# A change to a kernel

A Trainium2 kernel in Tile for eight cores. Each change is traced through the code before it is run; then its result is given, and at the end why.

## The inputs

From the reference program:

~~~python
kernel_name = 'mk_cond_seq_d1_seqx_r4_5a38b0'
_drawn_inputs = setup_float32
def setup_float32(seed: int=0):
    np.random.seed(seed)
    _w = jnp.asarray
    def _rec_inputs():
        import jax
        import jax.numpy as jnp
        _rk = jax.random.key(0)
        x = -0.0003929 + 0.9999 * jax.random.normal(jax.random.fold_in(_rk, 1), (16, 256, 256), jnp.float32)
        _lenS = 256 - jax.random.randint(jax.random.fold_in(_rk, 7), (16,), 0, max(1, 256 // 4) + 1, jnp.int32)
        _lenS2 = 256 - jax.random.randint(jax.random.fold_in(_rk, 8), (16,), 0, max(1, 256 // 4) + 1, jnp.int32)
        cond_256 = -0.0209273 + 1.04763 * jax.random.normal(jax.random.fold_in(_rk, 11), (16, 64), jnp.float32)
        return (x, cond_256)
    x, cond_256 = _rec_inputs()
    def _L0_cond_setup():
        import jax, jax.numpy as jnp
        import numpy as np
        EPS = 1e-06
        def act_quant(x):
            scale = 127.0 / jnp.clip(jnp.max(jnp.abs(x), axis=-1, keepdims=True), 1e-05, None)
            return jnp.clip(jnp.round(x * scale), -128.0, 127.0) / scale
        def weight_quant(w):
            scale = 1.0 / jnp.clip(jnp.mean(jnp.abs(w)), 1e-05, None)
            return jnp.clip(jnp.round(w * scale), -1.0, 1.0) / scale
        key = jax.random.key(0)
        k0, k1, k2, k3, k4 = jax.random.split(key, 5)
        B, S, D, FF, C = (4, 1024, 256, 1024, 64)
        return {'x': jax.random.normal(k0, (B, S, D), jnp.float32), 'cond': jax.random.normal(k1, (B, C), jnp.float32), 'norm_w': jax.random.normal(k2, (D, C), jnp.float32) * 0.02, 'up_w': jax.random.normal(k3, (2 * FF, D), jnp.float32) * 0.02, 'down_w': jax.random.normal(k4, (D, FF), jnp.float32) * 0.02}
    _L0_cond_all = _L0_cond_setup()
    _L0_cond_in = {k: v for k, v in _L0_cond_all.items() if k in ('norm_w', 'up_w', 'down_w')}
    del _L0_cond_all
    return {'x': x, 'cond_256': cond_256, 'L0_cond_norm_w': _L0_cond_in['norm_w'], 'L0_cond_up_w': _L0_cond_in['up_w'], 'L0_cond_down_w': _L0_cond_in['down_w']}
def setup_float32(seed=0):
    import zlib
    import numpy as np
    out = dict(_drawn_inputs(seed))
    spreads = {}
    factors = {'cond_256': 8.0, 'L0_cond_norm_w': 8.0}
    for name, (base, spread) in spreads.items():
        noise = np.random.default_rng([zlib.crc32(name.encode()), seed]).standard_normal(out[name].shape)
        drawn = base * np.exp(spread * noise) if base else spread * noise
        out[name] = jnp.asarray(drawn.astype(out[name].dtype))
    for name, factor in factors.items():
        out[name] = (out[name] * factor).astype(out[name].dtype)
    return out
def setup_inputs():
    return {k: jnp.asarray(v).astype(jnp.bfloat16) for k, v in setup_float32(0).items()}
~~~

## The kernel

This version passes the check below.

~~~python
import contextlib
import concourse.bass as bass
import concourse.tile as tile
from concourse import mybir
from concourse.libnrt import PhysicalAddress, logical_to_physical_core_id
from concourse.masks import make_identity
from concourse.replica_groups import get_dma_mask_from_physical
BF16 = mybir.dt.bfloat16
FP16 = mybir.dt.float16
FP32 = mybir.dt.float32
ACT = mybir.ActivationFunctionType
ALU = mybir.AluOpType
AX = mybir.AxisListType
CORES = 8
NT = 4
OFF = 1536.0
def input_shard_spec():
    eight = ("core_a", "core_b", "hbm")
    return {"x": (eight, None, None), "cond_256": (eight, None)}
def kernel(tc, ins, outs):
    nc = tc.nc
    E = mybir.EngineType
    x, cond = ins["x"], ins["cond_256"]
    norm_w, up_w, down_w = ins["L0_cond_norm_w"], ins["L0_cond_up_w"], ins["L0_cond_down_w"]
    out_v = outs[0][:, :, :].rearrange("(r b) (p k) d -> b k p r d", r=CORES, p=128)
    with (
        tc.sbuf_pool(name="const", bufs=1) as cp,
        tc.sbuf_pool(name="work", bufs=1) as wp,
        tc.psum_pool(name="pt", bufs=2) as pt,
        tc.psum_pool(name="pu", bufs=4) as pu,
        tc.psum_pool(name="py", bufs=2) as py,
        contextlib.ExitStack() as stack,
    ):
        def const(name, shape, dt=FP32):
            return cp.tile([128] + shape, dt, name=name)
        groups = [((1, 4), (4, 8))] * (NT - 1) + [((1, 4), (4, 6), (6, 8))]
        slot = {(j, g): i for i, (j, g) in enumerate((j, g) for j in range(NT) for g in groups[j])}
        recv = {
            (j, (lo, hi)): const(f"recv{j}{lo}", [hi - lo, 256], BF16) for j, (lo, hi) in slot
        }
        shared = {key: r[:] for key, r in recv.items()}
        own = [const(f"own{b}", [2, 256], BF16) for b in range(2)]
        out_sb = [own[j // 2][:, j % 2, :] for j in range(NT)]
        x_sb = const("x_sb", [2, 2, 256], BF16)
        nw_sb = const("nw_sb", [2, 64], BF16)
        cd_sb = const("cd_sb", [2, 64], BF16)
        upT = {f0: const(f"upT{f0}", [2, 512], BF16) for f0 in (0, 4, 8, 12)}
        dnT = const("dnT", [8, 256], BF16)
        zero = const("zero", [512], BF16)
        id_b = const("id_b", [128], BF16)
        ones = const("ones", [128])
        nhalf = const("nhalf", [1])
        noff = const("noff", [1])
        warm = const("warm", [1])
        prod = const("prod", [64])
        sc = {(dt, b): const(f"sc{dt}{b}", [1]) for dt in range(2) for b in range(2)}
        hT = {(dt, b): const(f"hT{dt}{b}", [2, 128], BF16) for dt in range(2) for b in range(2)}
        ssq = [const(f"ssq{j}", [1]) for j in range(NT)]
        junk = const("junk", [256], BF16)
        ms = [const(f"ms{j}", [1]) for j in range(NT)]
        rstd = [const(f"rstd{j}", [2]) for j in range(2)]
        fl2 = [const(f"fl{b}", [2]) for b in range(2)]
        fl = [fl2[j // 2][:, j % 2 : j % 2 + 1] for j in range(NT)]
        cap = [const(f"cap{j}", [1]) for j in range(NT)]
        vs = {(3, 0): const("vs30", [512])}
        asum = const("asum", [1])
        absw = [const(f"absw{h}", [4, 256], BF16) for h in range(2)]
        ones_b = const("ones_b", [1], BF16)
        mean = const("mean", [1])
        wsc = const("wsc", [1])
        ta = [const(f"ta{h}", [4, 256], FP16) for h in range(2)]
        wqT = [const(f"wqT{h}", [4, 256], FP16) for h in range(2)]
        id_h = const("id_h", [128], FP16)
        cut = (2, 3)
        hq = [const(f"hq{j}", [1025 + (j in cut)], BF16) for j in range(NT)]
        sq = [const(f"sq{j}", [1]) for j in range(NT)]
        qo = [const(f"qo{j}", [1024], FP16) for j in range(NT)]
        bm = [const(f"bm{j}", [1]) for j in range(NT)]
        rr = const("rr", [1])
        dx = const("dx", [128], BF16)
        rb = [const(f"rb{j}", [1]) for j in range(NT)]
        u2 = [const(f"u{b}", [2]) for b in range(2)]
        u = [u2[j // 2][:, j % 2 : j % 2 + 1] for j in range(NT)]
        inv = [const(f"inv{j}", [1]) for j in range(NT)]
        qT = [[const(f"qT{j}{h}", [4, 128], FP16) for h in range(2)] for j in range(NT)]
        psx, pvg, gg, psy = {}, {}, {}, {}
        def load_up(f0):
            nc.sync.dma_start_transpose(upT[f0][:], up_w[f0 * 128 : f0 * 128 + 512, :])
        def load_dn():
            nc.sync.dma_start_transpose(dnT[:], down_w[:, :])
        def warm_mm(n):
            pw = py.tile([128, 512], FP32, name="pw", tag="y")
            for _ in range(n):
                nc.tensor.matmul(pw[:], zero[:, 0:128], zero[:], start=True, stop=True)
        def square(j):
            nc.scalar.activation(
                junk[:], x_sb[:, j // 2, j % 2, :], ACT.Square, accum_out=ssq[j][:]
            )
        in_t = ((2, 0, "g"), (2, 0, "v"), (0, 1, "v"), (1, 1, "v"))
        def up_half(j, ch, which):
            pool, tag = (pt, "t") if (j, ch, which) in in_t else (pu, "u")
            ps = pool.tile([128, 512], FP32, name="p" + which, tag=tag)
            pvg[j, ch, which] = ps
            f0 = 4 * ch + (8 if which == "g" else 0)
            for dt in range(2):
                nc.tensor.matmul(
                    ps[:], hT[dt, j // 2][:, j % 2, :], upT[f0][:, dt, :],
                    start=dt == 0, stop=dt == 1,
                )
        def up_first(which):
            f0 = 8 if which == "g" else 0
            for i in range(2):
                pool, tag = (pu, "u") if which == "g" else (py, "y")
                ps = pool.tile([128, 256], FP32, name="p" + which, tag=tag)
                pvg[0, i, which, 0] = ps
                for dt in range(2):
                    nc.tensor.matmul(
                        ps[:], hT[dt, 0][:, 0, :], upT[f0][:, dt, i * 256 : i * 256 + 256],
                        start=dt == 0, stop=dt == 1,
                    )
        def gelu_first(i):
            g = wp.tile([128, 256], FP32, name="g", tag=f"g00{i}")
            gg[0, i, 0] = g
            nc.scalar.activation(g[:], pvg[0, i, "g", 0][:], ACT.Gelu, scale=rstd[0][:, 0:1])
        def mult_first(i):
            nc.vector.tensor_tensor(
                hq[0][:, i * 256 : i * 256 + 256], pvg[0, i, "v", 0][:], gg[0, i, 0][:], ALU.mult
            )
        def up_mm(j, ch):
            up_half(j, ch, "g")
            up_half(j, ch, "v")
        def gelu(j, ch):
            g = wp.tile([128, 512], vs[j, ch].dtype if (j, ch) in vs else FP32, name="g", tag=f"g{j}{ch}")
            gg[j, ch] = g
            nc.scalar.activation(g[:], pvg[j, ch, "g"][:], ACT.Gelu, scale=rstd[j // 2][:, j % 2 : j % 2 + 1])
        def mult(j, ch):
            v = vs[j, ch] if (j, ch) in vs else pvg[j, ch, "v"]
            nc.vector.tensor_tensor(
                hq[j][:, ch * 512 : (ch + 1) * 512], v[:], gg[j, ch][:], ALU.mult
            )
        def copy_v(j, ch):
            nc.scalar.activation(vs[j, ch][:], pvg[j, ch, "v"][:], ACT.Copy)
        def mult_p(j, ch):
            nc.gpsimd.tensor_tensor(
                hq[j][:, ch * 512 : (ch + 1) * 512], vs[j, ch][:], gg[j, ch][:], ALU.mult
            )
        def absmax(j, ch, part=0):
            width = 256 if j in cut else 512
            with nc.allow_low_precision(reason="a maximum of bf16 values is a bf16 value"):
                nc.vector.tensor_reduce(
                    bm[j][:] if ch else hq[j][:, 1024 + part : 1025 + part],
                    hq[j][:, 512:] if ch else hq[j][:, part * 256 : part * 256 + width],
                    AX.X, ALU.max, apply_absolute_value=True,
                )
        def s_rcp(j):
            nc.vector.reciprocal(rb[j][:], bm[j][:])
        def s_s(j, eng=nc.vector):
            eng.tensor_scalar(sq[j][:], rb[j][:], 127.0, cap[j][:], ALU.mult, ALU.min)
        def s_inv(j):
            nc.vector.scalar_tensor_tensor(
                inv[j][:], bm[j][:], fl[j][:], u[j][:], ALU.max, ALU.mult
            )
        def quant(j, h, eng):
            cols = slice(h * 512, (h + 1) * 512)
            eng.tensor_scalar(qo[j][:, cols], hq[j][:, cols], sq[j][:], OFF, ALU.mult, ALU.add)
        def trans_q(j, h):
            pool, tag = (pt, "t") if j < 2 else (pu, "u")
            pq = pool.tile([128, 4, 128], FP32, name="pq", tag=tag)
            for k in range(4):
                f = h * 4 + k
                nc.tensor.matmul(
                    pq[:, k, :], qo[j][:, f * 128 : (f + 1) * 128], id_h[:],
                    start=True, stop=True,
                )
            return pq
        def evac_a(j, h, pq, lo=0, hi=4):
            nc.scalar.activation(qT[j][h][:, lo:hi, :], pq[:, lo:hi, :], ACT.Copy, bias=-OFF)
        def evac_v(j, h, pq, lo=0, hi=4):
            nc.vector.tensor_scalar_add(qT[j][h][:, lo:hi, :], pq[:, lo:hi, :], -OFF)
        started = set()
        def y_mm(j, lhsT, rhs, stop):
            if j not in started:
                psy[j] = py.tile([128, 256], FP32, name="ps_y", tag="y")
            nc.tensor.matmul(psy[j][:], lhsT, rhs, start=j not in started, stop=stop)
            started.add(j)
        def y_half(j, h, stop=False, ks=range(4)):
            for k in ks:
                y_mm(j, qT[j][h][:, k, :], wqT[h][:, k, :], stop and k == 3)
        def fin(j):
            nc.vector.scalar_tensor_tensor(
                out_sb[j][:], psy[j][:], inv[j][:], x_sb[:, j // 2, j % 2, :], ALU.mult, ALU.add
            )
        def mk_u(j):
            if j == 1:
                nc.vector.tensor_scalar(u[j][:], fl[j][:], wsc[:], 1e5, ALU.mult, ALU.mult)
            else:
                nc.vector.tensor_scalar(
                    u[j][:], rstd[j // 2][:, j % 2 : j % 2 + 1], mean[:], 1 / 127.0, ALU.mult, ALU.mult
                )
        def s_r():
            nc.vector.tensor_tensor(rr[:].bitcast(BF16)[:, 1:2], sq[1][:], u[1][:], ALU.mult)
        def s_rinv():
            nc.vector.reciprocal(inv[1][:], rr[:])
        def mk_dx():
            nc.gpsimd.tensor_scalar(dx[:], id_b[:], rr[:], 1.0, ALU.mult, ALU.mult)
        def y_x(j, stop=False):
            y_mm(j, dx[:], x_sb[:, j // 2, j % 2, :], stop)
        def fin_a(j):
            nc.scalar.activation(own[j // 2][:, j % 2, :], psy[j][:], ACT.Copy, scale=inv[j][:])
        def mk_rstd(j):
            nc.vector.tensor_scalar(ms[j][:], ssq[j][:], 1.0 / 256.0, 1e-6, ALU.mult, ALU.add)
            nc.gpsimd.tensor_tensor(rstd[j // 2][:, j % 2 : j % 2 + 1], ms[j][:], nhalf[:], ALU.pow)
        def mk_floor(j):
            nc.gpsimd.tensor_scalar(
                fl[j][:], ms[j][:], rstd[j // 2][:, j % 2 : j % 2 + 1], 1e-5, ALU.mult, ALU.mult
            )
        def mk_cap(j):
            nc.gpsimd.tensor_scalar(
                cap[j][:], rstd[j // 2][:, j % 2 : j % 2 + 1], 127e5, 1.0, ALU.mult, ALU.mult
            )
        def scale_col(dt, b):
            nc.vector.tensor_tensor_reduce(
                prod[:], nw_sb[:, dt, :], cd_sb[:, b, :], 1.0, 1.0, ALU.mult, ALU.add,
                sc[dt, b][:],
            )
        def scale_x(dt, b):
            nc.vector.tensor_scalar_mul(hT[dt, b][:], psx[b][:, dt], sc[dt, b][:])
        def trans_x(b):
            ps = pt.tile([128, 2, 2, 128], BF16, name="psx", tag="t")
            psx[b] = ps
            for dt in range(2):
                for k in range(2):
                    nc.tensor.transpose(
                        ps[:, dt, k, :], x_sb[:, b, k, dt * 128 : (dt + 1) * 128], id_b[:]
                    )
        def abs_dve(h):
            nc.vector.tensor_scalar(
                absw[h][:].bitcast(mybir.dt.uint32),
                dnT[:, 4 * h : 4 * h + 4, :].bitcast(mybir.dt.uint32),
                0x7FFF7FFF, None, ALU.bitwise_and,
            )
        def abs_pe():
            ps = py.tile([128, 1], FP32, name="ps_a", tag="y")
            for i in range(16):
                c = i % 2 * 128
                nc.tensor.matmul(
                    ps[:], absw[i // 8][:, i // 2 % 4, c : c + 128], ones_b[:],
                    start=i == 0, stop=i == 15,
                )
            return ps
        def mean_abs(ps):
            nc.vector.tensor_copy(out=asum[:], in_=ps[:])
            ps_m = py.tile([128, 1], FP32, name="ps_m", tag="y")
            nc.tensor.matmul(ps_m[:], ones[:], asum[:], start=True, stop=True)
            return ps_m
        def mk_mean(ps_m):
            nc.vector.tensor_scalar(mean[:], ps_m[:], 1.0 / 262144.0, 1e-5, ALU.mult, ALU.max)
        def mk_wsc():
            nc.vector.reciprocal(wsc[:], mean[:])
        def ternary_a(h, eng):
            eng.tensor_scalar(
                ta[h][:], dnT[:, h * 4 : h * 4 + 4, :], wsc[:], OFF, ALU.mult, ALU.add
            )
        def ternary_b(h):
            nc.scalar.activation(wqT[h][:], ta[h][:], ACT.Sign, bias=noff[:])
        def gather(j):
            for arm in tc.SwitchCoreId([E.Pool, E.SP], n=128):
                base = arm.logical - arm.logical % 8
                rank = arm.logical % 8
                phys = [
                    logical_to_physical_core_id(base + r, arm.node_id_4, trn_type="TRN2")
                    for r in range(8)
                ]
                masks = [get_dma_mask_from_physical(p, phys[0]) for p in phys]
                if rank == 0:
                    if j == 0:
                        cc.wait_entry_barrier(synchronizes=list(shared.values()))
                    b, k = j // 2, j % 2
                    if k == 1:
                        nc.gpsimd.dma_start(out=out_v[b, :, :, 0, :].rearrange("k p d -> p k d"), in_=own[b][:])
                    for lo, hi in groups[j]:
                        recvd = recv[j, (lo, hi)]
                        inc = sum(m.bit_count() for m in masks[lo:hi])
                        cc.wait_inc(cc.sems[slot[j, (lo, hi)]], inc, acquire=[shared[j, (lo, hi)]])
                        nc.sync.dma_start(
                            out=out_v[b, k, :, lo:hi, :], in_=recvd[:]
                        )
                else:
                    pa = PhysicalAddress.from_phys(phys[0], node_id=arm.node_id_4)
                    to = next(g for g in groups[j] if g[0] <= rank < g[1])
                    cc.remote_dma(
                        recv[j, to][:, rank - to[0], :], out_sb[j][:],
                        remote_sem=cc.sems[slot[j, to]], pid=pa.pnc, routing_id=pa.rid,
                        dma_engine_mask=masks[rank], local_sem=cc.sems[len(slot)],
                    )
                    if j == NT - 1:
                        cc.wait_inc(
                            cc.sems[len(slot)], NT * masks[rank].bit_count(),
                            acquire_for_writing=[o[:] for o in out_sb], block_collective=True,
                        )
        with tc.manual_schedule(engines={E.PE, E.Activation, E.DVE, E.SP, E.Pool}):
            nc.sync.dma_start(
                out=x_sb[:], in_=x[:, :, :].rearrange("b (p k) d -> p b k d", p=128)
            )
            nc.scalar.dma_start(out=cd_sb[:], in_=cond[:, :].partition_broadcast(128))
            nc.gpsimd.dma_start(out=nw_sb[:], in_=norm_w[:, :].rearrange("(t p) c -> p t c", p=128))
            load_up(8)
            load_up(0)
            load_dn()
            load_up(12)
            load_up(4)
            nc.vector.memzero(zero[:])
            nc.vector.memset(warm[:], 0.0)
            nc.scalar.activation(warm[:], warm[:], ACT.Gelu)
            make_identity(nc, id_b[:])
            nc.vector.memset(nhalf[:], -0.5)
            nc.vector.memset(ones_b[:], 1.0)
            nc.vector.memset(rr[:], 0.0)
            nc.vector.memset(noff[:], -OFF)
            nc.vector.memset(ones[:], 1.0)
            nc.vector.tensor_copy(out=id_h[:], in_=id_b[:])
            warm_mm(5)
            trans_x(0)
            trans_x(1)
            warm_mm(1)
            square(0)
            scale_col(0, 0)
            mk_rstd(0)
            scale_col(1, 0)
            scale_x(0, 0)
            scale_x(1, 0)
            square(1)
            mk_rstd(1)
            scale_col(0, 1)
            scale_col(1, 1)
            scale_x(0, 1)
            scale_x(1, 1)
            square(2)
            mk_rstd(2)
            square(3)
            mk_rstd(3)
            up_first("g")
            gelu_first(0)
            gelu_first(1)
            up_first("v")
            mult_first(0)
            mult_first(1)
            up_mm(1, 0)
            gelu(1, 0)
            up_mm(2, 0)
            gelu(2, 0)
            absmax(0, 0)
            mult(1, 0)
            up_mm(3, 0)
            gelu(3, 0)
            for j in range(4):
                mk_floor(j)
            for j in range(4):
                mk_cap(j)
            abs_dve(0)
            abs_dve(1)
            mult(2, 0)
            copy_v(3, 0)
            mult_p(3, 0)
            ps_a = abs_pe()
            up_half(0, 1, "g")
            gelu(0, 1)
            ps_m = mean_abs(ps_a)
            absmax(1, 0)
            mk_mean(ps_m)
            up_half(0, 1, "v")
            up_half(1, 1, "g")
            gelu(1, 1)
            up_half(2, 1, "g")
            up_half(1, 1, "v")
            up_half(2, 1, "v")
            absmax(2, 0, 0)
            mk_wsc()
            ternary_a(0, nc.gpsimd)
            mult(0, 1)
            ternary_a(1, nc.gpsimd)
            cc = stack.enter_context(
                tc.collective(
                    replica_groups=[list(range(CORES))],
                    shared_outs=list(shared.values()),
                    sems=len(slot) + 1,
                )
            )
            gelu(2, 1)
            ternary_b(0)
            ternary_b(1)
            absmax(0, 1)
            mk_u(0)
            s_rcp(0)
            absmax(2, 0, 1)
            s_s(0)
            mult(1, 1)
            quant(0, 0, nc.gpsimd)
            quant(0, 1, nc.gpsimd)
            absmax(1, 1)
            mk_u(1)
            s_rcp(1)
            s_s(1, nc.gpsimd)
            mult(2, 1)
            absmax(3, 0, 0)
            absmax(2, 1)
            s_r()
            s_rcp(2)
            absmax(3, 0, 1)
            s_inv(0)
            s_rinv()
            up_mm(3, 1)
            pq = [trans_q(0, 0), trans_q(0, 1)]
            evac_a(0, 0, pq[0])
            evac_a(0, 1, pq[1])
            y_half(0, 0)
            gelu(3, 1)
            quant(1, 0, nc.gpsimd)
            quant(1, 1, nc.gpsimd)
            s_s(2, nc.gpsimd)
            quant(2, 0, nc.gpsimd)
            mk_dx()
            quant(2, 1, nc.gpsimd)
            pq10 = trans_q(1, 0)
            evac_a(1, 0, pq10)
            y_half(0, 1, True)
            pq11 = trans_q(1, 1)
            evac_a(1, 1, pq11)
            mult(3, 1)
            fin(0)
            gather(0)
            absmax(3, 1)
            y_half(1, 0)
            pq20 = trans_q(2, 0)
            y_half(1, 1)
            y_x(1, True)
            pq21 = trans_q(2, 1)
            evac_a(2, 0, pq20)
            fin_a(1)
            gather(1)
            evac_a(2, 1, pq21)
            mk_u(2)
            s_rcp(3)
            mk_u(3)
            s_s(3)
            s_inv(2)
            quant(3, 0, nc.vector)
            quant(3, 1, nc.vector)
            s_inv(3)
            y_half(2, 0)
            pq = [trans_q(3, 0), trans_q(3, 1)]
            y_half(2, 1, True)
            evac_a(3, 0, pq[0], 0, 2)
            evac_a(3, 0, pq[0], 2, 4)
            evac_v(3, 1, pq[1])
            fin(2)
            gather(2)
            y_half(3, 0)
            y_half(3, 1, True)
            fin(3)
            gather(3)
~~~

## The check

Each version is built for the chip and then run in the instruction-level simulator with its race detector on. The run must end, and the outputs must be finite and agree with the reference within bounds. A version can fail by a data race, a semaphore race, a deadlock, NaN or inf, wrong values, a read of memory that it has not written, or a refusal by the build. The simulator fills memory that was never written with NaN and refuses most reads of bytes that still belong to an earlier tile. Tile gives a tile its slot at its first write; tiles of one tag take their slots in the order in which the code first writes them, while other ready work may be reordered; a deadlock over slots is found when the kernel is built.

## Change 1, to the kernel above

~~~diff
--- before.py
+++ after.py
@@ -97,16 +97,19 @@
                 junk[:], x_sb[:, j // 2, j % 2, :], ACT.Square, accum_out=ssq[j][:]
             )
         in_t = ((2, 0, "g"), (2, 0, "v"), (0, 1, "v"), (1, 1, "v"))
-        def up_half(j, ch, which):
+        def up_half(j, ch, which, dts=(0, 1)):
+            f0 = 4 * ch + (8 if which == "g" else 0)
+            if dts[0] == 0:
+                up_tile(j, ch, which)
+            for dt in dts:
+                nc.tensor.matmul(
+                    pvg[j, ch, which][:], hT[dt, j // 2][:, j % 2, :], upT[f0][:, dt, :],
+                    start=dt == 0, stop=dt == 1,
+                )
+        def up_tile(j, ch, which):
             pool, tag = (pt, "t") if (j, ch, which) in in_t else (pu, "u")
             ps = pool.tile([128, 512], FP32, name="p" + which, tag=tag)
             pvg[j, ch, which] = ps
-            f0 = 4 * ch + (8 if which == "g" else 0)
-            for dt in range(2):
-                nc.tensor.matmul(
-                    ps[:], hT[dt, j // 2][:, j % 2, :], upT[f0][:, dt, :],
-                    start=dt == 0, stop=dt == 1,
-                )
         def up_first(which):
             f0 = 8 if which == "g" else 0
             for i in range(2):
@@ -248,8 +251,9 @@
                     start=i == 0, stop=i == 15,
                 )
             return ps
-        def mean_abs(ps):
+        def mk_asum(ps):
             nc.vector.tensor_copy(out=asum[:], in_=ps[:])
+        def mean_abs():
             ps_m = py.tile([128, 1], FP32, name="ps_m", tag="y")
             nc.tensor.matmul(ps_m[:], ones[:], asum[:], start=True, stop=True)
             return ps_m
@@ -365,11 +369,13 @@
             ps_a = abs_pe()
             up_half(0, 1, "g")
             gelu(0, 1)
-            ps_m = mean_abs(ps_a)
+            mk_asum(ps_a)
+            up_half(1, 1, "g", (0,))
+            ps_m = mean_abs()
             absmax(1, 0)
             mk_mean(ps_m)
             up_half(0, 1, "v")
-            up_half(1, 1, "g")
+            up_half(1, 1, "g", (1,))
             gelu(1, 1)
             up_half(2, 1, "g")
             up_half(1, 1, "v")
@@ -377,7 +383,9 @@
             absmax(2, 0, 0)
             mk_wsc()
             ternary_a(0, nc.gpsimd)
+            mk_u(3)
             mult(0, 1)
+            mk_u(2)
             ternary_a(1, nc.gpsimd)
             cc = stack.enter_context(
                 tc.collective(
@@ -397,6 +405,7 @@
             mult(1, 1)
             quant(0, 0, nc.gpsimd)
             quant(0, 1, nc.gpsimd)
+            s_inv(0)
             absmax(1, 1)
             mk_u(1)
             s_rcp(1)
@@ -407,8 +416,6 @@
             s_r()
             s_rcp(2)
             absmax(3, 0, 1)
-            s_inv(0)
-            s_rinv()
             up_mm(3, 1)
             pq = [trans_q(0, 0), trans_q(0, 1)]
             evac_a(0, 0, pq[0])
@@ -422,7 +429,8 @@
             mk_dx()
             quant(2, 1, nc.gpsimd)
             pq10 = trans_q(1, 0)
-            evac_a(1, 0, pq10)
+            evac_a(1, 0, pq10, 0, 2)
+            evac_a(1, 0, pq10, 2, 4)
             y_half(0, 1, True)
             pq11 = trans_q(1, 1)
             evac_a(1, 1, pq11)
@@ -430,6 +438,7 @@
             fin(0)
             gather(0)
             absmax(3, 1)
+            s_rinv()
             y_half(1, 0)
             pq20 = trans_q(2, 0)
             y_half(1, 1)
@@ -439,14 +448,12 @@
             fin_a(1)
             gather(1)
             evac_a(2, 1, pq21)
-            mk_u(2)
             s_rcp(3)
-            mk_u(3)
+            s_inv(2)
             s_s(3)
-            s_inv(2)
+            s_inv(3)
             quant(3, 0, nc.vector)
             quant(3, 1, nc.vector)
-            s_inv(3)
             y_half(2, 0)
             pq = [trans_q(3, 0), trans_q(3, 1)]
             y_half(2, 1, True)
~~~

### Trace

1. Hunks in the diff's order:
   - `up_half` gains `dts`. The allocation moves to `up_tile`, which fills `pvg[j, ch, which]` only if `dts[0] == 0`.
   - `mean_abs` is split into `mk_asum` (DVE copy from PSUM) and a PE matmul into a tag "y" tile.
   - `up_half(1, 1, "g", (0,))` is issued between `mk_asum` and `mean_abs`. Its dt=1 half stays where the whole call was.
   - `mk_u(3)` and `mk_u(2)` move up, around `mult(0, 1)`.
   - `s_inv(0)` moves up, behind the quants of tile 0.
   - `s_inv(0)` and `s_rinv()` leave the place before `up_mm(3, 1)`.
   - `evac_a(1, 0, pq10)` becomes two halves, 0:2 and 2:4.
   - `s_rinv()` now follows `absmax(3, 1)`.
   - Tail: the `mk_u` calls go, and `s_inv(2)` and `s_inv(3)` surround `s_s(3)`, ahead of `quant(3, ...)`.

2. The split `up_half`: is every default call unchanged? With `dts=(0, 1)`, `dts[0]` is 0, so `up_tile` runs and two matmuls follow with start/stop of True/False and False/True. The call `(0,)` allocates and issues start=True, stop=False. The call `(1,)` does not allocate, finds `pvg[1, 1, "g"]` and issues start=False, stop=True. `up_tile` is defined after `up_half` but before any call, so the name resolves. Both halves use f0 = 4 + 8 = 12, hence `upT[12]`, and the operands `hT[0, 0]` and `hT[1, 0]`, written by `scale_x(0, 0)` and `scale_x(1, 0)`. `load_up(12)` already feeds `up_half(0, 1, "g")`, issued just before.

3. The open accumulation group: can another matmul clear its bits? Between the halves PE issues the `ps_m` matmul (tag "y") and two matmuls of `up_half(0, 1, "v")` (in `in_t`, tag "t"). The Trainium skill's PSUM page states that a first matmul clears the bits of its own 2 KiB bank in the written quadrants. The [128, 512] FP32 tile of (1, 1, "g") fills 512 × 4 = 2048 bytes, one bank. The other tiles come from different pools and each is padded to a bank. The dt=1 matmul therefore adds to intact bits. `gelu(1, 1)` is still after it, so no partial sum is read.

4. Slots of tag "u" (four). First writes in order: 1, 2 = the two `up_first("g")` tiles; 3 = g(1,0); 4 = v(1,0); 5 = g(3,0); 6 = v(3,0); 7 = g(0,1); 8 = g(1,1); 9 = g(2,1); 10 = v(2,1); 11, 12 = g and v of (3,1); then the four `pq` tiles of j = 2, 3. The order is as before; only the position of 8 on PE changed. Could tile 8 now wait on something behind it? With slots in turn it takes tile 4's slot, freed by `mult(1, 0)`, which stands on DVE before `abs_dve(0)`. PE already needed `abs_dve` for `abs_pe`. `gelu(1, 0)` for tile 3's slot and `copy_v(3, 0)` are also earlier in ACT's order. No wait points forward.

5. Slots of tags "y" and "t". In "y" the order stays the two `pw` tiles, the two `up_first("v")` tiles, `ps_a`, `ps_m`, then psy 0 to 3. `ps_m` takes the slot of the second "v" tile, released by `mult_first(1)`, long before. In "t" (0,1,"v") reuses the bank of (2,0,"g"), whose reader `gelu(2, 0)` is earlier, and (1,1,"v") reuses (2,0,"v"), read by `mult(2, 0)`. Neither sequence changed.

6. `mk_asum` and `mean_abs`: DVE writes `asum` from `ps[:]`, after the sixteenth matmul of `abs_pe`. PE then issues g(1,1) dt=0 and the `ps_m` matmul reading `asum`. A cycle would need `mk_asum` to wait on g(1,1). It waits only on `ps_a`, so this is free of one.

7. The moved `mk_u(3)` and `mk_u(2)`: they read `rstd[1][:, 1:2]`, `rstd[1][:, 0:1]` and `mean`. The `rstd` columns come from Pool's `mk_rstd(3)` and `mk_rstd(2)`, issued before `up_first`. `mean` is written by `mk_mean(ps_m)`, which precedes `mk_wsc()` and so these calls. The outputs are columns 1 and 0 of `u2[1]`. No other line writes them once the tail calls are removed, so the values survive to `s_inv`. Same-engine order alone is not enough by the skill's Vector page, but Tile tracks the RAW on `mean` and adds what is needed.

8. `s_inv(0)`: reads `bm[0]` (from `absmax(0, 1)`), `fl[0]` (Pool, early) and `u[0]` (`mk_u(0)`). All stand before its new place. `inv[0]` is next read by `fin(0)`, much later. Its three operands are SBUF at partition 0, so no quadrant mismatch arises.

9. `s_rinv()` later: does its reader still follow? `inv[1]` is read by `fin_a(1)`, which comes after `absmax(3, 1)` and `s_rinv()` in the code. `rr` is set by the memset and `s_r()`, not rewritten in between; `mk_dx` only reads it. The new wait puts ACT's `fin_a(1)` behind DVE's `mult(3, 1)`, `fin(0)` and `absmax(3, 1)`. `mult(3, 1)` needs `gelu(3, 1)`, which stands earlier on ACT, and v(3,1) on PE before `trans_q(0, 0)`. `fin(0)` needs `y_half(0, 1, True)`, which needs `evac_a(0, 1, ...)`, earlier on ACT. Nothing DVE needs up to `s_rinv()` is behind `fin_a(1)` on ACT, so the loop does not close.

10. What PE needs from that delay: psy[2] takes psy[0]'s bank, freed by `fin(0)`; psy[3] takes psy[1]'s, freed by `fin_a(1)`. `trans_q(2, 1)` takes v(2,1)'s slot, freed by `mult(2, 1)`. `trans_q(2, 0)` takes g(2,1)'s, freed by `gelu(2, 1)`. All releases precede their users.

11. The split `evac_a(1, 0)`: the halves write `qT[1][0][:, 0:2, :]` and `[:, 2:4, :]`, together 4 × 128, from the same ranges of `pq10`. Each is a Copy with bias -1536, FP32 PSUM to FP16 SBUF. `y_half(1, 0)` reads k = 0..3 after both. `trans_q(1, 1)` goes to the other "t" slot, so no bank is shared; full cover.

12. Tail: `s_rcp(3)` reads `bm[3]`, complete after `absmax(3, 1)`. `s_inv(2)` reads `bm[2]`, `fl[2]` and `u[2]`. `s_s(3)` reads `rb[3]` and `cap[3]`. `s_inv(3)` reads `bm[3]`, `fl[3]` and the early `u[3]`. The quants follow with `sq[3]` set. `fin(2)` and `fin(3)` come afterwards, and every input has a writer ahead.

13. The collective part, `gather` and its semaphore counts are untouched. No SBUF tile is added, so space stays as it was.

14. Weighing: no stale read, slot cycle or changed formula was found; the arithmetic is the same with other timing. The riskiest new access is the group of (1, 1, "g") left open across other matmuls. It is closed by `start=dt == 0` in a bank of its own and by `gelu(1, 1)` after the dt=1 half. The forecast is a pass.

Verdict before the run: it passes the check (chance of passing: 94 in 100).

### Result

The version passed the check.

## Why change 1 passed

A near version read memory that it had not written, or went out of bounds:

~~~text
concourse.bass_interp.WorkerFailure: Worker process crashed during simulation: 1 (exit code 1), 2 (exit code 1), 3 (exit code 1), 4 (exit code 1), 5 (exit code 1), 6 (exit code 1), 7 (exit code 1), 8 (exit code 1)
Worker 1 raised RuntimeError: Attempt to read data for sbuf tensor inv1_197 (id: 94) accessed memory that's uninitialized
(The other workers' errors are in this exception's `raised`, and on stderr.)
~~~

From that version to this one:

~~~diff
--- before.py
+++ after.py
@@ -439,4 +439,5 @@
             gather(0)
             absmax(3, 1)
+            s_rinv()
             y_half(1, 0)
             pq20 = trans_q(2, 0)
@@ -448,5 +449,4 @@
             gather(1)
             evac_a(2, 1, pq21)
-            s_rinv()
             s_rcp(3)
             s_inv(2)
~~~

The easiest place to break was the move of `s_rinv()`. `s_rinv` is the only writer of `inv[1]` (`nc.vector.reciprocal(inv[1][:], rr[:])`), and `fin_a(1)` reads it as `scale=inv[j][:]`. Removing it before `up_mm(3, 1)` is harmless only because `s_rinv()` now stands after `absmax(3, 1)`, still ahead of `fin_a(1)` in the code. Tile orders a read against the writes traced before it, so ScalarE waits for that VectorE write. That wait closes no loop: what `fin(0)` and `absmax(3, 1)` need from ScalarE, at the latest `evac_a(0, 1, pq[1])` and `gelu(3, 1)`, stands earlier in its order.

The near version put `s_rinv()` after `evac_a(2, 1, pq21)`, behind the reader. Its message names `inv1_197` as uninitialized: that is the read in `fin_a(1)`, the one reader of `inv[1]`, although the message does not name the instruction. The rule, that never-written memory must as a rule not be read, comes from the check and the message.

The other risk also closes. The (1, 1, "g") sum stays open across other matmuls, but its 512 FP32 values fill a 2 KiB bank of their own. By the Trainium skill's PSUM page a `first_mm` clears only the bits of its own bank, in the quadrants it writes.

The trace in hindsight. The forecast was right. Step 9 decided it: it checks that `fin_a(1)` comes after "`absmax(3, 1)` and `s_rinv()` in the code", and that the later wait closes no cycle. Step 14 names the open (1, 1, "g") group as the riskiest access, while the near run shows the order of `s_rinv()` and `fin_a(1)` to be the sharper edge; step 9 had already closed it. The pass settles the slot and loop questions of steps 4, 5, 9 and 10 for the build and simulator; nothing here was run on a chip.

To carry over. When a change moves the only writer of a buffer later, find every reader and check that the writer still precedes each in code order, then that the new wait makes no cycle between the engines.
